# A change to a kernel

A Trainium2 kernel in raw Bass for eight cores. Each change is traced through the code before it is run; then its result is given, and at the end why.

## The inputs

The reference program's inputs, by name, type and shape, before any split over the cores:

~~~text
L0_attn_x: float32 [16, 2048, 1024]
L0_attn_conv_w: float32 [1024, 7]
L0_attn_norm1_w: float32 [1024]
L0_attn_norm2_w: float32 [1024]
L0_attn_Wdecay: float32 [1024, 1024]
L0_attn_bdecay: float32 [1024]
L0_attn_Wgate: float32 [1024, 1024]
L0_attn_bgate: float32 [1024]
L0_attn_state_scale: float32 []
L0_attn_Wk: float32 [1024, 256]
L0_attn_M: float32 [256, 256]
L0_attn_Wmem: float32 [256, 1024]
L0_attn_mem_scale: float32 []
L0_attn_Wc: float32 [3072, 1024]
L0_attn_bc: float32 [1024]
L0_attn_Wup: float32 [1024, 4096]
L0_attn_Wg: float32 [1024, 4096]
L0_attn_Wdown: float32 [4096, 1024]
L0_ffn_gate_W: float32 [1024, 8]
L0_ffn_W1: float32 [8, 1024, 512]
L0_ffn_b1: float32 [8, 512]
L0_ffn_W2: float32 [8, 512, 1024]
L0_ffn_b2: float32 [8, 1024]
L0_ffn_Ws1: float32 [1024, 512]
L0_ffn_bs1: float32 [512]
L0_ffn_Ws2: float32 [512, 1024]
L0_ffn_bs2: float32 [1024]
L0_ffn_route_scale: float32 []
~~~

## The kernel

This version passes the check below. Parts that the changes do not touch are left out, as marked.

~~~python
import numpy as np
from collections import Counter
from contextlib import ExitStack
import concourse.bass as bass
import concourse.mybir as mybir
from concourse.bass_utils import run_bass_kernel_spmd
F32 = mybir.dt.float32
BF16 = mybir.dt.bfloat16
I32 = mybir.dt.int32
AF = mybir.ActivationFunctionType
ALU = mybir.AluOpType
AX = mybir.AxisListType
P = 128
T = 2048
NSEQ = 2
D = 1024
DC = D // P
FT = 512
NF = T // FT
NTILE = T // P
TPF = FT // P
DM = 256
DF = 4096
E = 8
H = 512
HP = 8
NT = NSEQ * NTILE
NB = NSEQ * NF
FC = DF // P
NCH = 24
RING = 5
KB = 1024
TJ = NTILE * 2 + 7
NJ = NSEQ * TJ
TJ4 = (TJ + 3) // 4 * 4
SB0 = 16512
ROUTE_AT = 4
ROUTE_STEPS = 15
RANK_AT = ROUTE_AT + 3
TOK_AT = ROUTE_AT + ROUTE_STEPS
SUM_AT = TJ + 5
UNITS = [("zz", 0), ("zz", 1), ("zz", 2), ("k", 0), ("zz", 3), ("zz", 4), ("h2", 0), ("zz", 5), ("h2", 1),
         ("zz", 6), ("zz", 7)]
MIX = [(0, 0, 16), (1, 0, 10), (0, 16, 18), (1, 10, 18), (2, 0, 18), (3, 0, 9), (3, 9, 18)]
LOC_AT = {2: (0, 0), 3: (0, 2), 5: (1, 0), 6: (1, 2)}
NXG = 4
IN_TURN = [(tt, step) for tt in range(TPF) for step in range(5)]
SKEWED = sorted(IN_TURN, key=lambda p: (2 * p[0] + p[1], p[0]))
class Waits:
    def __init__(self, eng):
        self.eng = eng
        self.seen = {}
    def wait_ge(self, sem, value):
        if value > self.seen.get(sem.name, 0):
            self.eng.wait_ge(sem, value)
            self.seen[sem.name] = value
class Chain:
    def __init__(self, w, sem):
        self.w = w
        self.sem = sem
        self.n = 0
    def step(self, inst):
        self.n += 1
        inst.then_inc(self.sem, 1)
    def sync(self):
        if self.n:
            self.w.wait_ge(self.sem, self.n)
class Region:
    def __init__(self, nc, base):
        self.nc = nc
        self.at = base
    def take(self, name, shape, dt=F32):
        size = 2 if dt == BF16 else 4
        n = size * int(np.prod(shape[1:]))
        t = self.nc.alloc_sbuf_tensor_at(name, list(shape), dt, offset=self.at)
        self.at += (n + 31) // 32 * 32
        assert self.at <= 229344, (name, self.at)
        return t
def build():
    nc = bass.Bass("TRN2", target_bir_lowering=False)
    def din(name, shape, dt=F32):
        return nc.dram_tensor(name, list(shape), dt, kind="ExternalInput").ap()
    x_in = din("x", [NSEQ, T, D])
    y_out = nc.dram_tensor("y", [NSEQ, T, D], F32, kind="ExternalOutput").ap()
    Wdecay = din("Wdecay", [D, D]); Wgate = din("Wgate", [D, D])
    Wk = din("Wk", [D, DM]); M_i = din("M", [DM, DM]); Wmem = din("Wmem", [DM, D])
    Wc = din("Wc", [3 * D, D])
    Wg = din("Wg", [D, DF]); Wup = din("Wup", [D, DF]); Wdown = din("Wdown", [DF, D])
    W1 = din("W1", [E, D, H]); W2 = din("W2", [E, H, D])
    Ws1 = din("Ws1", [D, H]); Ws2 = din("Ws2", [H, D])
    gateW = din("gateW", [D, E])
    n1w_i = din("n1w_c", [P, DC]); n2w_i = din("n2w_c", [P, DC])
    bd_i = din("bd_c", [P, DC]); bg_i = din("bg_c", [P, DC])
    cw_i = din("cw_cols", [P, DC * 7])
    bc_i = din("bc_all", [P, D]); bs1_i = din("bs1_c", [P, 4])
    b1_i = din("b1z", [P, H]); b2_i = din("b2s", [E + 1, D])
    ss_i = din("ss", [P, 1]); ms_i = din("ms", [P, 1]); rs_i = din("rs", [P, 1])
    def scratch(name, shape, dt):
        return nc.dram_tensor(name, shape, dt, kind="Internal").ap()
    scr_w = scratch("scr_w", [NCH, P, 4096], BF16)
# ... lines 101 to 107 left out
    def const(name, a):
        return nc.inline_tensor(np.ascontiguousarray(a, dtype=np.float32), name).ap()
# ... lines 110 to 112 left out
    prow_i = const("prow_i", np.tile(np.arange(P) - P, (P, 1)))
    wrev_i = const("wrev_i", np.tile(np.arange(E, 0, -1), (P, 1)))
    mask_i = const("mask_i", np.tile(np.arange(E * NTILE) % NTILE > 0, (P, 1)))
    full_i = const("full_i", np.tile(np.arange(2 * NTILE) * P, (P, 1)))
    jrow_i = const("jrow_i", np.tile(np.arange(TJ4), (P, 1)))
    es = ExitStack()
    with es:
        def sem(name):
            return es.enter_context(nc.semaphore(name))
        keep = Region(nc, SB0)
        eye_f = keep.take("eye_f", [P, P])
        at_eye = keep.at
        eye_b = keep.take("eye_b", [P, P], BF16)
        eye_s = keep.take("eye_s", [P, 1, 32])
# ... lines 127 to 133 left out
        carA = keep.take("carA", [P, DC]); carC = keep.take("carC", [P, DC])
        at_st = keep.at
        S1c = keep.take("S1c", [P, NT]); R1c = keep.take("R1c", [P, NT])
        NMSc = keep.take("NMSc", [P, NT]); NMRc = keep.take("NMRc", [P, NT])
# ... lines 138 to 140 left out
        ve = keep.take("ve", [P, 2, TPF]); neghalf = keep.take("neghalf", [P, TPF])
        at_gt = keep.at
        tri = keep.take("tri", [P, P], BF16); ones_p = keep.take("ones_p", [P, P], BF16)
        gateW_b = keep.take("gateW_b", [P, DC, E], BF16)
# ... lines 145 to 148 left out
        GT = Region(nc, at_gt).take("GT", [E + 1, 8 * P], BF16)
        assert at_gt + 2 * KB <= keep.at
        TOK = [keep.take(f"TOK{s}", [P, TJ], I32) for s in range(NSEQ)]
        rt = Region(nc, at_st)
        DST = [rt.take(f"DST{s}", [P, TJ], I32) for s in range(NSEQ)]
        assert rt.at <= at_st + 4 * 4 * NT
        bs1c = keep.take("bs1c", [P, 4]); b2s = keep.take("b2s", [E + 1, D], BF16)
        b1z = keep.take("b1z", [P, H], BF16)
# ... lines 157 to 160 left out
        TE = [keep.take(f"TE{s}", [P, TJ4], I32) for s in range(NSEQ)]
        GF = [keep.take(f"GF{s}", [P, NTILE, E + 1], BF16) for s in range(NSEQ)]
        mvo = keep.take("mvo", [P, 2, 2]); ro = keep.take("ro", [P, 2, 1]); nmo = keep.take("nmo", [P, 2, 1])
        top = keep.at
        ab = Region(nc, top)
        WdV = ab.take("WdV", [P, DC, D], BF16); WgV = ab.take("WgV", [P, DC, D], BF16)
        at_wk = ab.at
        WkV = ab.take("WkV", [P, DC, DM], BF16)
        diags = ab.take("diags", [P, DC * 7, 32], BF16)
        ab.at = max(ab.at, top + 50 * KB)
        at_wc = ab.at
        Wc1V = ab.take("Wc1V", [P, DC, D], BF16); Wc2V = ab.take("Wc2V", [P, DC, D], BF16)
        at_y = ab.at
        YV = ab.take("YV", [P, 2, D], BF16)
        bcb = ab.take("bcb", [P, D])
        at_tmp = ab.at
        hT = ab.take("hT", [P, DC, HP + FT], BF16)
        dk = [ab.take(f"dk{i}", [P, 1 + FT]) for i in range(2)]
# ... lines 179 to 184 left out
        stT = ab.take("stT", [P, DC, FT], BF16)
        at_h2 = ab.at
        h2 = ab.take("h2", [P, TPF, D], BF16)
        h2Tst = ab.take("h2Tst", [P, DC, FT], BF16)
        XT = Region(nc, ab.at).take("XT", [P, DC, DM], BF16)
        hn = ab.take("hn", [P, TPF, D], BF16)
        at_xr = ab.at
        xr = ab.take("xr", [P, 8, D])
        WmV = ab.take("WmV", [P, 2, D], BF16); M_b = ab.take("M_b", [P, 2, DM], BF16)
        Wc3V = Region(nc, at_h2).take("Wc3V", [P, DC, D], BF16)
        rg = Region(nc, top)
        ring = [rg.take(f"ring{i}", [P, 4096], BF16) for i in range(RING)]
        h2Tin = [rg.take(f"h2Tin{i}", [P, DC, FT], BF16) for i in range(2)]
        assert h2Tin[1] is not None and top + 48 * KB <= at_wc
        at_g = rg.at
        gT = rg.take("gT", [P, FC, FT], BF16)
        at_z = rg.at
        zb = rg.take("zb", [P, TPF, D]); xb = rg.take("xb", [P, 2, D])
        at_s = rg.at
        slu = [rg.take(f"slu{i}", [P, FT]) for i in range(2)]
        xnr = rg.take("xnr", [P, TPF, D], BF16)
        xnT = rg.take("xnT", [P, DC, FT], BF16)
        at_b = rg.at
        xg = [rg.take(f"xg{i}", [P, D], BF16) for i in range(NXG)]
        at_c = rg.at
        Ws1V = rg.take("Ws1V", [P, DC, H], BF16)
        xs = [rg.take(f"xs{i}", [P, DC, FT], BF16) for i in range(2)]
        at_p = rg.at + 2 * KB
        page_at = [at_p + 8 * KB * i for i in range(4)]
        page_at += [top + 40 * KB, top + 48 * KB]
        page_at += [top + 8 * KB * i for i in (2, 3, 4, 0, 1)]
        page_at += [at_g + 16 * KB, at_g + 24 * KB] + [at_z + 8 * KB * i for i in range(3)]
        page = [Region(nc, a).take(f"page{i}", [P, E * H], BF16) for i, a in enumerate(page_at)]
        rt = Region(nc, at_g)
        hsT = [rt.take(f"hsT{i}", [P, 4, FT], BF16) for i in range(4)]
        rt = Region(nc, at_s)
        xgT = [rt.take(f"xgT{i}", [P, DC, P], BF16) for i in range(2)]
        yev = [rt.take(f"yev{i}", [P, D]) for i in range(2)]
        Ws2V = rt.take("Ws2V", [P, 4, D], BF16)
        assert rt.at <= at_b
        rt = Region(nc, at_c)
        yb1 = [rt.take(f"yb1_{i}", [P, D]) for i in range(3)]
        yb2 = [rt.take(f"yb2_{i}", [P, D]) for i in range(2)]
        at_hg = rt.at
        hg = rt.take("hg", [P, H], BF16)
        hgT = rt.take("hgT", [P, 4, P], BF16)
        x1b = rt.take("x1b", [P, D])
        assert rt.at <= at_p
        yb1L = [Region(nc, page_at[3 + i]).take(f"yb1L_{i}", [P, D]) for i in range(5)]
        yb2L = [Region(nc, page_at[3 + i] + 4 * KB).take(f"yb2L_{i}", [P, D]) for i in range(5)]
        Ws1L = Region(nc, page_at[2]).take("Ws1L", [P, DC, H], BF16)
        xsL = [Region(nc, page_at[i]).take(f"xsL{i}", [P, DC, FT], BF16) for i in range(2)]
        x1L = [Region(nc, at_c + 4 * KB * i).take(f"x1L_{i}", [P, D]) for i in range(5)]
        xsP = Region(nc, page_at[4]).take("xsP", [P, DC, FT], BF16)
        rt = Region(nc, at_c)
        sc = rt.take("sc", [P, NTILE, E]); oh1 = rt.take("oh1", [P, NTILE, E]); oh2 = rt.take("oh2", [P, NTILE, E])
        t1 = rt.take("t1", [P, NTILE, E]); t2 = rt.take("t2", [P, NTILE, E])
        m1 = rt.take("m1", [P, NTILE, 1]); m2 = rt.take("m2", [P, NTILE, 1]); mx = rt.take("mx", [P, NTILE, 1])
        picks = rt.take("picks", [P, E, NTILE], BF16)
        rk = rt.take("rk", [P, 2, E * NTILE]); cum = rt.take("cum", [P, E, NTILE]); base = rt.take("base", [P, E, NTILE])
        over = rt.take("over", [P, E, NTILE]); nt = rt.take("nt", [P, E, 1]); incl = rt.take("incl", [P, E, 1])
        past = rt.take("past", [P, TJ4, E]); tj = rt.take("tj", [P, TJ4])
        assert rt.at <= at_c + 8 * KB
        rt = Region(nc, at_c)
        onp = rt.take("onp", [P, 2 * NTILE, P], BF16)
# ... lines 250 to 253 left out
        dest = rt.take("dest", [P, TJ]); spare = rt.take("spare", [P, TJ]); held = rt.take("held", [P, TJ])
        assert rt.at <= at_hg
        pp = [es.enter_context(nc.psum_tensor(f"pp{i}", [P, 1024], F32)) for i in range(4)]
        def bank(b):
            return pp[b // 2][:, (b % 2) * FT:(b % 2 + 1) * FT]
        def bankb(b, half_):
            return bank(b).bitcast(BF16)[:, half_ * FT:(half_ + 1) * FT]
        pairs = (pp[2], pp[3])
        def half(ap, hh):
            return ap[:, hh * FT:(hh + 1) * FT]
        def rows(dram, G):
            return dram[G // NTILE, (G % NTILE) * P:(G % NTILE + 1) * P, :]
        def kcn(dram):
            return dram.rearrange("(c p) n -> p c n", p=P)
        def pen(dram):
            return dram.rearrange("e p n -> p e n")
# ... lines 270 to 272 left out
        N_EYE = 1 + 1 + 2 + 1 + 2 + 1
        N_SETUP = N_EYE + 1 + 1
# ... lines 275 to 292 left out
        gu_acc = sem("gu_acc"); silu_ready = sem("silu_ready"); ff_ready = sem("ff_ready")
        down_acc = sem("down_acc"); z_added = sem("z_added")
        mix_in = [sem(f"mix_in{i}") for i in range(TPF)]; xres_in = [sem(f"xres_in{i}") for i in range(2)]
        varz_ready = sem("varz_ready"); rz_ready = sem("rz_ready"); varx_ready = sem("varx_ready")
        x1_ready = sem("x1_ready"); rx_ready = sem("rx_ready"); xn_ready = sem("xn_ready")
        x1_out = [sem(f"x1_out{i}") for i in range(TPF)]
        xnrow_out = [sem(f"xnrow_out{i}") for i in range(TPF)]
        xnT_acc = sem("xnT_acc"); xnT_ready = sem("xnT_ready"); xnT_ready_dve = sem("xnT_ready_dve"); xnT_out = sem("xnT_out")
        logit_acc = sem("logit_acc"); lg_ready = sem("lg_ready"); score_ready = sem("score_ready")
        picks_ready = sem("picks_ready"); gf_ready = sem("gf_ready")
        rank_acc = sem("rank_acc"); rank_copied = sem("rank_copied"); slots_ready = sem("slots_ready")
        ones_ready = sem("ones_ready"); tok_acc = sem("tok_acc"); tok_ready = sem("tok_ready")
        cast_e = sem("cast_e")
        w1_in = sem("w1_in"); w2_in = sem("w2_in")
        ws1_in = sem("ws1_in"); ws2_in = sem("ws2_in"); xs_in = [sem(f"xs_in{i}") for i in range(NF)]
        sh1_acc = sem("sh1_acc"); hs_ready = sem("hs_ready"); sh2_acc = sem("sh2_acc")
        gt_acc = sem("gt_acc"); gt_ready = sem("gt_ready")
        xg_in = [sem(f"xg_in{i}") for i in range(NXG)]
        t1_acc = sem("t1_acc"); xgT_ready = sem("xgT_ready"); h_acc = sem("h_acc"); gelu_ready = sem("gelu_ready")
        t2_acc = sem("t2_acc"); hgT_ready = sem("hgT_ready"); y_acc = sem("y_acc"); y_copied = sem("y_copied")
        y_st = [sem(f"y_st{i}") for i in range(2)]
        yb_in = [sem(f"yb_in{i}") for i in range(3)]; ybL_in = [sem(f"ybL_in{i}") for i in range(5)]
        sum1_ready = sem("sum1_ready"); sum2_ready = sem("sum2_ready"); varo_ready = sem("varo_ready")
        ro_ready = sem("ro_ready"); normed_ready = sem("normed_ready")
        x1b_in = sem("x1b_in")
        out_ready = sem("out_ready"); out_ready_pool = sem("out_ready_pool")
        y_out_done = [sem(f"y_out_done{i}") for i in range(3)]; y_out_doneL = [sem(f"y_out_doneL{i}") for i in range(5)]
        def chunk_freed(w, n):
            b, r = n // NCH, n % NCH
            if r < 16:
                w.wait_ge(gu_acc, 2 * (FC * b + 4 * (r // 2) + 3) + 1 + r % 2)
            else:
                w.wait_ge(down_acc, 32 * b + 4 * (r - 16) + 4)
        def x1_landed(w):
            for i in range(TPF):
                w.wait_ge(x1_out[i], 16 * NB)
        def xnrows_landed(w, b):
            for i in range(TPF):
                w.wait_ge(xnrow_out[i], 16 * b)
        def by_dve(i):
            return i < NTILE or i % 4 == 3
        def added(w, i):
            n = sum(by_dve(k) == by_dve(i) for k in range(i + 1))
            w.wait_ge(out_ready if by_dve(i) else out_ready_pool, n)
        def x1_in(w, q):
            w.wait_ge(x_land[q % 5], 16 * (NT // 8 + q // 5 + 1))
        def sum_bufs(i):
            if i < NTILE:
                return yb1[i % 3], yb2[i % 2], yb_in[i % 3], 32 * (i // 3 + 1)
            q = i - NTILE
            return yb1L[q % 5], yb2L[q % 5], ybL_in[q % 5], 32 * (q // 5 + 1)
        def sum_pair(i):
            return pp[3] if i < NTILE or i % 2 == 0 else pp[2]
        def sync_program(sp):
            w = Waits(sp)
            def load_x(G):
                sp.dma_start(out=xr[:, G % 8], in_=rows(x_in, G)).then_inc(x_land[G % 8], 16)
            def store_h2T(F):
                w.wait_ge(h2T_ready, DC * (F + 1))
                sp.dma_start(out=scr_h2T[F], in_=h2Tst[:]).then_inc(h2T_out, 16)
            def load_h2T(b):
                w.wait_ge(h2T_out, 16 * (b + 1))
                if b >= 2:
                    w.wait_ge(gu_acc, 2 * FC * (b - 1))
                else:
                    w.wait_ge(conv_acc, 2 * NB)
                    w.wait_ge(k_acc, 2 * NB)
                if b == 1:
                    w.wait_ge(comb_acc, 2 * NT)
                sp.dma_start(out=h2Tin[b % 2][:], in_=scr_h2T[b]).then_inc(h2Tin_in[b % 2], 16)
            def load_chunk(n):
                if n < 4:
                    w.wait_ge(zz_acc, 2 * DC * NB)
                elif n < RING:
                    w.wait_ge(conv_acc, 2 * NB)
                    w.wait_ge(k_acc, 2 * NB)
                else:
                    chunk_freed(w, n - RING)
                w.wait_ge(cast_out, 16 * NCH)
                sp.dma_start(out=ring[n % RING][:], in_=scr_w[n % NCH]).then_inc(ring_in[n % RING], 16)
# ... lines 373 to 398 left out
            def load_page(i):
                w.wait_ge(cast_e, 16 * 18)
                sp.dma_start(out=page[i][:], in_=scr_e[i]).then_inc(w1_in if i < 8 else w2_in, 16)
            def load_xs(b, dst):
                w.wait_ge(xnT_out, 16 * (b + 1))
                sp.dma_start(out=dst, in_=scr_xnT[b]).then_inc(xs_in[b % NF], 16)
            def store_xnT(b):
                w.wait_ge(xnT_ready, DC * (b + 1) if b < NB - 1 else DC * b + 4)
                if b == NB - 1:
                    w.wait_ge(xnT_ready_dve, 4)
                sp.dma_start(out=scr_xnT[b], in_=xnT[:]).then_inc(xnT_out, 16)
# ... lines 410 to 440 left out
            for i in range(2):
                w.wait_ge(x1_out[i], 16 * NB)
            w.wait_ge(xn_ready, NT - 2)
            load_page(13)
            w.wait_ge(sh1_acc, 12)
            load_page(4)
            w.wait_ge(x1_ready, NT)
            load_page(15)
            x1_landed(w)
            w.wait_ge(xn_ready, NT)
            load_page(14)
            store_xnT(NB - 1)
            w.wait_ge(h_acc, RANK_AT)
            w.wait_ge(logit_acc, NB)
            w.wait_ge(xnT_out, 16 * NB)
            sp.dma_start(out=Ws2V[:], in_=scr_e[17].rearrange("p (c n) -> p c n", c=4)).then_inc(ws2_in, 16)
            def load_sum(i):
                s, t = i // NTILE, i % NTILE
                y1, y2, landed, _ = sum_bufs(i)
                last = (s + 1) * TJ
                for k in range(2):
                    w.wait_ge(y_st[k], 16 * ((last + 1 - k) // 2))
                if s == 0:
                    w.wait_ge(tok_ready, 2)
                    if i >= 3:
                        w.wait_ge(y_out_done[i % 3], 16 * (i // 3))
                    if i >= 2:
                        w.wait_ge(sum2_ready, i - 1)
                else:
                    w.wait_ge(h_acc, NJ)
                    if t >= 5:
                        w.wait_ge(y_out_doneL[t % 5], 16 * (t // 5))
                for k, y in enumerate((y1, y2)):
                    sp.dma_start(out=y[:], in_=scr_y[s][k * T + t * P:k * T + (t + 1) * P, :]).then_inc(landed, 16)
            def load_x1(i):
                if i < NTILE:
                    if i:
                        added(w, i - 1)
                    sp.dma_start(out=x1b[:], in_=rows(scr_x1, i)).then_inc(x1b_in, 16)
                else:
                    q = i - NTILE
                    if q >= 5:
                        added(w, i - 5)
                    sp.dma_start(out=x1L[q % 5][:], in_=rows(scr_x1, i)).then_inc(x_land[q % 5], 16)
            def store_out(i):
                added(w, i)
                done = y_out_done[i % 3] if i < NTILE else y_out_doneL[(i - NTILE) % 5]
                sp.dma_start(out=rows(y_out, i), in_=sum_bufs(i)[0][:]).then_inc(done, 16)
# ... lines 489 to 517 left out
        def gpsimd_program(pool):
# ... lines 519 to 536 left out
            def cast_chunk(r):
                if r < 16:
                    j, src = r // 2, (Wg, Wup)[r % 2]
                    out = scr_w[r].rearrange("p (c n) -> p c n", c=DC)
                    pool.dma_start(out=out, in_=kcn(src[:, j * FT:(j + 1) * FT])).then_inc(cast_out, 16)
                else:
                    dh, q = (r - 16) // 4, (r - 16) % 4
                    out = scr_w[r].rearrange("p (c n) -> p c n", c=DC)
                    pool.dma_start(out=out, in_=kcn(Wdown[q * 1024:(q + 1) * 1024, dh * FT:(dh + 1) * FT])
                                   ).then_inc(cast_out, 16)
            def halo(F):
                if F:
                    w.wait_ge(conv_acc, 2 * F)
                if F % NF:
                    w.wait_ge(hT_ready, DC * F)
                    pool.tensor_copy(hT[:, :, 0:HP], hT[:, :, FT:FT + HP]).then_inc(halo_ready, 1)
                else:
                    pool.memset(hT[:, :, 0:HP], 0.0).then_inc(halo_ready, 1)
            def block_rstd(F):
                s = slice(F * TPF, (F + 1) * TPF)
                w.wait_ge(var_ready, F + 1)
                own.step(pool.tensor_scalar_add(ve[:, 0], mv[:, :, 1], 1e-11))
                own.step(pool.tensor_scalar_add(ve[:, 1], mv[:, :, 1], 1e-5))
                own.sync()
                pool.tensor_tensor(S1c[:, s], ve[:, 0], neghalf[:], ALU.pow)
                pool.tensor_tensor(R1c[:, s], ve[:, 1], neghalf[:], ALU.pow).then_inc(rstd_ready, 1)
# ... lines 563 to 594 left out
            def gather_x(n):
                s = n // TJ
                w.wait_ge(tok_ready, s + 1)
                xnrows_landed(w, NF * (s + 1))
                if n >= NXG:
                    w.wait_ge(t1_acc, n - NXG + 1)
                pool.indirect_dma_start(
                    out=xg[n % NXG][:], out_offset=None, in_=scr_xn[s],
                    in_offset=bass.IndirectOffsetOnAxis(ap=TOK[s][:, n % TJ:n % TJ + 1], axis=0)
                ).then_inc(xg_in[n % NXG], 16)
            def after(b, tt, step):
                G = b * TPF + tt
# ... lines 607 to 624 left out
            for b in range(NB + 1):
# ... lines 626 to 630 left out
                for tt in range(TPF):
                    G = b * TPF + tt
                    if b:
                        w.wait_ge(x1_out[tt], 16 * b)
                    else:
                        w.wait_ge(h2_ready, NT)
                        for i in range(4):
                            w.wait_ge(mix_out[i], 16 * NB)
                    pool.dma_start(out=zb[:, tt], in_=rows(scr_mix, G)).then_inc(mix_in[tt], 16)
                    if tt < 2:
                        pool.dma_start(out=xb[:, tt], in_=rows(x_in, G)).then_inc(xres_in[tt], 16)
                if 1 <= b <= 5:
                    for i in range(6 + 2 * b, 8 + 2 * b):
                        cast_page(i)
                if b == NB - 1:
                    for n in range(NXG):
                        gather_x(n)
            last_row = pool.to_reg(2 * T - 1)
            def scatter_y(n):
                s = n // TJ
                w.wait_ge(y_copied, 2 * (n + 1))
                pool.indirect_dma_start(
                    out=scr_y[s], out_offset=bass.IndirectOffsetOnAxis(ap=DST[s][:, n % TJ:n % TJ + 1], axis=0),
                    in_=yev[n % 2][:], in_offset=None, bounds_check=last_row, oob_is_err=False).then_inc(y_st[n % 2], 16)
            def sum_scale(i):
                sl = i % 2
                w.wait_ge(varo_ready, i + 1)
                own.step(pool.tensor_scalar_add(ro[:, sl], mvo[:, sl, 1:2], 1e-5))
                own.sync()
                own.step(pool.tensor_tensor(ro[:, sl], ro[:, sl], neghalf[:, 0:1], ALU.pow))
                own.step(pool.tensor_scalar_mul(nmo[:, sl], mvo[:, sl, 0:1], -1.0))
                own.sync()
                pool.tensor_tensor(nmo[:, sl], nmo[:, sl], ro[:, sl], ALU.mult).then_inc(ro_ready, 1)
            def add_x1(i):
                q = i - NTILE
                y1 = sum_bufs(i)[0]
                w.wait_ge(normed_ready, i + 1)
                x1_in(w, q)
                pool.tensor_tensor(y1[:], y1[:], x1L[q % 5][:], ALU.add).then_inc(out_ready_pool, 1)
            for n in range(NJ):
                if n >= 2:
                    scatter_y(n - 2)
                if n + NXG < NJ:
                    gather_x(n + NXG)
# ... lines 675 to 683 left out
        def tensor_program(pe):
            w = Waits(pe)
            def turn_rows(src, b0, p):
                for ci in range(2):
                    for tt in range(TPF):
                        c = 2 * p + ci
                        i = pe.transpose(bankb(b0, ci)[:, tt * P:(tt + 1) * P], src[:, tt, c * P:(c + 1) * P],
                                         eye_b[:])
                return i
            def turn_x(F):
                w.wait_ge(hn_ready, TPF * (F + 1))
                for p in range(4):
                    b0 = (2, 3, 0, 1)[p]
                    if F >= 1:
                        w.wait_ge(sig_ready, 2 * DC * F)
                    if F == 1:
                        w.wait_ge(Y_ready, 4)
                    turn_rows(hn, b0, p).then_inc(xT_acc, 1)
            def turn_h2(F, q, b0s):
                w.wait_ge(h2_ready, TPF * (F + 1))
                for k, b0 in enumerate(b0s):
                    turn_rows(h2, b0, 2 * q + k).then_inc(h2T_acc, 1)
            def pair_emptied(F, u):
                if u < 0:
                    return
                kind, c = UNITS[u]
                if kind == "zz":
                    w.wait_ge(sig_ready, 2 * (F * DC + c) + 2)
                elif kind == "k":
                    w.wait_ge(kT_ready, 2 * (F + 1))
                elif F:
                    w.wait_ge(h2T_ready, DC * (F - 1) + 4 * c + 4)
                else:
                    pair_emptied(F, u - 2)
# ... lines 718 to 733 left out
            def mix(F, tt, k0, k1):
                G = F * TPF + tt
# ... lines 736 to 741 left out
                for kc in range(k0, k1):
# ... lines 743 to 749 left out
                    for hh in range(2):
                        i = pe.matmul(half(pt, hh), lhs, half(rhs, hh), start=(kc == 0), stop=(kc == 17))
                        if kc == 17:
                            i.then_inc(comb_acc, 1)
# ... lines 754 to 809 left out
            def turn_xn(b):
                w.wait_ge(xn_ready, TPF * (b + 1))
                w.wait_ge(z_added, 8 * (b + 1))
                for p in range(4):
                    turn_rows(xnr, 4 + p, p).then_inc(xnT_acc, 1)
            def logits(b):
                w.wait_ge(gateW_in, 16)
                if b < NB - 1:
                    w.wait_ge(xnT_ready, DC * (b + 1))
                else:
                    w.wait_ge(xnT_ready, DC * b + 4)
                    w.wait_ge(xnT_ready_dve, 4)
                for tt in range(TPF):
                    for kc in range(DC):
                        i = pe.matmul(bank(7)[:, tt * E:(tt + 1) * E], xnT[:, kc, tt * P:(tt + 1) * P],
                                      gateW_b[:, kc, :], start=(kc == 0), stop=(kc == DC - 1))
                i.then_inc(logit_acc, 1)
            def rank(s, b0):
                w.wait_ge(picks_ready, s + 1)
                w.wait_ge(route_in, 64)
                for k, tab in enumerate((tri, ones_p)):
                    i = pe.matmul(bank(b0)[:, k * P:(k + 1) * P], tab[:], picks[:].rearrange("p e t -> p (e t)"),
                                  start=True, stop=True)
                i.then_inc(rank_acc, 1)
            def fill_slots(s, b0):
                w.wait_ge(ones_ready, s + 1)
                for kt in range(2 * NTILE):
                    i = pe.matmul(bank(b0)[:, 0:3 * TJ], onp[:, kt], ont[:, kt].rearrange("p a j -> p (a j)"),
                                  start=(kt == 0), stop=(kt == 2 * NTILE - 1))
                i.then_inc(tok_acc, 1)
            w.wait_ge(h2T_ready, DC * (NB - 1))
            for b in range(NB):
# ... lines 842 to 845 left out
                for fc in range(FC):
                    N = b * FC + fc
# ... lines 848 to 888 left out
            def free(value):
                pe.free_register(pe.get_value_cache().lookup(value).val)
            raw = [pe.alloc_register(f"ex{i}") for i in range(4)]
            expert = {}
            def shared_in(b, wv, src, hcs=range(4)):
                w.wait_ge(ws1_in, 16 if b < NF else 32)
                w.wait_ge(xs_in[b % NF], 16 * (b // NF + 1))
                w.wait_ge(ff_ready, FC * NB)
                for hc in hcs:
                    if 4 * b + hc >= 2:
                        w.wait_ge(hs_ready, 4 * b + hc - 1)
                    for kc in range(DC):
                        i = pe.matmul(bank(2 + hc % 2), wv[:, kc, hc * P:(hc + 1) * P], src[:, kc, :],
                                      start=(kc == 0), stop=(kc == DC - 1))
                    i.then_inc(sh1_acc, 1)
            def turn_gates(s, h):
                w.wait_ge(gf_ready, s + 1)
                w.wait_ge(hs_ready, 4 * NF if s == 0 else 4 * (NF + 2 * h + 1))
                for t in range(8):
                    i = pe.transpose(bank(2).bitcast(BF16)[0:E + 1, t * P:(t + 1) * P], GF[s][:, 8 * h + t, :], eye_b[:])
                i.then_inc(gt_acc, 1)
            def shared_out(i):
# ... lines 911 to 917 left out
                elif i == NTILE + 1:
                    w.wait_ge(y_copied, 2 * NJ)
                elif i > 0:
                    w.wait_ge(sum1_ready, 2 * i)
                for hh in range(2):
                    pe.matmul(half(pt, hh), GT[:, t * P:(t + 1) * P], half(b2s, hh), start=True, stop=False)
                    for hc in range(4):
                        j = pe.matmul(half(pt, hh), hsT[b % NF][:, hc, tt * P:(tt + 1) * P], half(Ws2V[:, hc], hh),
                                      start=False, stop=(hc == 3))
                    j.then_inc(sh2_acc, 1)
            def turn_in(n):
                w.wait_ge(xg_in[n % NXG], 16 * (n // NXG + 1))
                if n >= 1:
                    w.wait_ge(xgT_ready, n)
                for c in range(DC):
                    i = pe.transpose(bank(0).bitcast(BF16)[:, c * P:(c + 1) * P], xg[n % NXG][:, c * P:(c + 1) * P], eye_b[:])
                i.then_inc(t1_acc, 1)
            def hidden(n):
# ... lines 936 to 944 left out
                if n == 0:
                    w.wait_ge(w1_in, 16 * 8)
                pe.matmul(bank(1), eye_b[:, bass.ds(v, 1)].to_broadcast([P, P]), b1z[:], start=True, stop=False)
                free(v * 2 + at_eye)
                for kc in range(DC):
                    i = pe.matmul(bank(1), xgT[n % 2][:, kc, :], page[kc][:, bass.ds(v * H, H)],
                                  start=False, stop=(kc == DC - 1))
                    free(v * H * 2 + page_at[kc])
                i.then_inc(h_acc, 1)
            def turn_hidden(n):
                w.wait_ge(gelu_ready, n + 1)
                if n >= 1:
                    w.wait_ge(hgT_ready, n)
                else:
                    w.wait_ge(hs_ready, 4 * NF)
                for hc in range(4):
                    i = pe.transpose(bankb(3, 0)[:, hc * P:(hc + 1) * P], hg[:, hc * P:(hc + 1) * P], eye_b[:])
                i.then_inc(t2_acc, 1)
            def expert_out(n):
                v = expert.pop(n)
                w.wait_ge(hgT_ready, n + 1)
                if n >= 1:
                    w.wait_ge(y_copied, 2 * n)
                if n == 0:
                    w.wait_ge(w2_in, 16 * 8)
                    w.wait_ge(xnT_ready, DC * (NB - 1) + 4)
                for hh in range(2):
                    for hc in range(4):
                        i = pe.matmul(half(pp[2], hh), hgT[:, hc, :], page[8 + 2 * hc + hh][:, bass.ds(v * FT, FT)],
                                      start=(hc == 0), stop=(hc == 3))
                        free(v * FT * 2 + page_at[8 + 2 * hc + hh])
# ... lines 976 to 1019 left out
        def vector_program(v):
# ... lines 1021 to 1036 left out
            own.sync()
            v.tensor_tensor(diags[:], *bass.broadcast_tensor_aps(eye_s[:], cw_c[:].rearrange("p (n o) -> p n o", o=1)),
                            ALU.mult).then_inc(dve_setup, 1)
            def row_stats(G):
                tt = G % TPF
                w.wait_ge(x_land[G % 8], 16 * (G // 8 + 1))
                for hh in range(2):
                    own.step(v.bn_stats(bns[:, tt, hh], half(xr[:, G % 8], hh)))
                own.sync()
                if tt == 0 and G:
# ... lines 1047 to 1052 left out
            def block_stats(F):
                s = slice(F * TPF, (F + 1) * TPF)
                w.wait_ge(rstd_ready, F + 1)
                own.step(v.tensor_scalar_mul(S1c[:, s], S1c[:, s], float((1 + 1e-6) ** -0.5)))
                own.step(v.scalar_tensor_tensor(NMRc[:, s], mv[:, :, 0], -1.0, R1c[:, s], ALU.mult, ALU.mult))
                own.sync()
                v.scalar_tensor_tensor(NMSc[:, s], mv[:, :, 0], -1.0, S1c[:, s],
                                       ALU.mult, ALU.mult).then_inc(stats_ready, 1)
            def decay(F, c):
                N = F * DC + c
# ... lines 1063 to 1083 left out
            for F in range(NB):
# ... lines 1085 to 1093 left out
                for tt in range(TPF):
                    G = F * TPF + tt
# ... lines 1096 to 1102 left out
                    for hh in range(2):
                        w.wait_ge(comb_acc, 2 * G + hh + 1)
                        v.scalar_tensor_tensor(half(xr[:, G % 8], hh), half(pairs[tt % 2], hh), NMRc[:, G:G + 1],
                                               half(xr[:, G % 8], hh), ALU.add, ALU.add).then_inc(mixed_ready, 1)
                    if tt == 0 and F + 1 < NB:
                        for k in range(2, TPF):
# ... lines 1109 to 1111 left out
            def finish(b, tt, step):
                G = b * TPF + tt
                seq, g = G // NTILE, G % NTILE
                own.sync()
                if step == 0:
                    w.wait_ge(z_added, 8 * (b + 1))
                    for hh in range(2):
                        own.step(v.bn_stats(bns[:, tt, hh], half(zb[:, tt], hh)))
                    own.sync()
                    v.bn_aggr(mvz[:, tt], bns[:, tt]).then_inc(varz_ready, 1)
# ... lines 1122 to 1128 left out
                elif step == 3:
                    w.wait_ge(x1_ready, G + 1)
                    for hh in range(2):
                        own.step(v.bn_stats(bns[:, tt, hh], half(zb[:, tt], hh)))
                    own.sync()
                    v.bn_aggr(mvx[:, tt], bns[:, tt]).then_inc(varx_ready, 1)
# ... lines 1135 to 1142 left out
            def take_logits(b):
                w.wait_ge(logit_acc, b + 1)
                if b == NF:
                    w.wait_ge(score_ready, 1)
                k = b % NF * TPF
                v.tensor_copy(lg[:, k:k + TPF, :].rearrange("p t e -> p (t e)"),
                              bank(7)[:, 0:TPF * E]).then_inc(lg_ready, 1)
            def spread(a, b_):
                return bass.broadcast_tensor_aps(a, b_)
            def first_best(out, score, best):
                own.sync()
                own.step(v.reduce_max(best[:, :, 0], score[:], axis=AX.X))
                own.sync()
                own.step(v.tensor_tensor(t2[:], *spread(score[:], best[:]), ALU.is_ge))
                own.sync()
                own.step(v.tensor_tensor(t2[:], *spread(t2[:], wrev[:]), ALU.mult))
                own.sync()
                own.step(v.reduce_max(mx[:, :, 0], t2[:], axis=AX.X))
                own.sync()
                own.step(v.tensor_tensor(out[:], *spread(t2[:], mx[:]), ALU.is_ge))
            def slot_of(k, out, oh):
                own.sync()
                own.step(v.tensor_mul(t1[:], oh[:], base[:].rearrange("p e t -> p t e")))
                own.sync()
                own.step(v.reduce_sum(slf[:, k, :, 0], t1[:], axis=AX.X))
                own.sync()
                own.step(v.tensor_copy(out[:], slf[:, k, :, 0]))
# ... lines 1170 to 1265 left out
            for b in range(NB):
                for fc in range(FC):
                    N = b * FC + fc
# ... lines 1269 to 1278 left out
                for dh in range(2):
                    for tt in range(TPF):
                        w.wait_ge(mix_in[tt], 16 * (b + 1))
                        w.wait_ge(down_acc, 32 * b + 16 * dh + 12 + tt + 1)
                        v.tensor_add(half(zb[:, tt], dh), half(zb[:, tt], dh), bank(4 + tt)).then_inc(z_added, 1)
                    if b == NF and dh == 0:
                        for k in range(4, 7):
# ... lines 1286 to 1291 left out
            def take_in(n):
                w.wait_ge(t1_acc, n + 1)
                if n >= 2:
                    w.wait_ge(h_acc, n - 1)
                v.tensor_copy(xgT[n % 2][:].rearrange("p c n -> p (c n)"), bank(0).bitcast(BF16)).then_inc(xgT_ready, 1)
            def summed(i, step):
                s, t, sl = i // NTILE, i % NTILE, i % 2
                y1, y2, landed, count = sum_bufs(i)
                if step == 0:
                    w.wait_ge(landed, count)
                    for hh in range(2):
                        w.wait_ge(sh2_acc, 2 * i + hh + 1)
                        v.scalar_tensor_tensor(half(y1, hh), half(y1, hh), G1[s][:, t], half(sum_pair(i), hh),
                                               ALU.mult, ALU.add).then_inc(sum1_ready, 1)
                    w.wait_ge(sum1_ready, 2 * (i + 1))
# ... lines 1307 to 1317 left out
                else:
                    w.wait_ge(sum2_ready, i + 1)
                    for hh in range(2):
                        own.step(v.bn_stats(bns[:, sl, hh], half(y1, hh)))
                    own.sync()
                    if i >= 2:
# ... lines 1324 to 1350 left out
        def scalar_program(s):
# ... lines 1352 to 1354 left out
            def normed(F):
                for tt in range(TPF):
                    G = F * TPF + tt
                    w.wait_ge(stats_ready, F + 1)
                    if F > 0:
                        w.wait_ge(xT_acc, 4 * F)
                    s.activation(hn[:, tt], xr[:, G % 8], AF.Identity, bias=NMSc[:, G:G + 1],
                                 scale=S1c[:, G:G + 1]).then_inc(hn_ready, 1)
            def take_x(F):
                for c in range(DC):
                    w.wait_ge(xT_acc, 4 * F + c // 2 + 1)
                    w.wait_ge(halo_ready, F + 1)
                    if F > 0:
                        w.wait_ge(scan_ready, DC * F)
                    s.activation(hT[:, c, HP:], bankb((2, 3, 0, 1)[c // 2], c % 2), AF.Identity,
                                 scale=n1w[:, c:c + 1]).then_inc(hT_ready, 1)
            def take_h2(F, q, b0s):
                w.wait_ge(dve_setup, N_SETUP)
                for c in range(4 * q, 4 * q + 4):
                    w.wait_ge(h2T_acc, 4 * F + c // 2 + 1)
                    if F > 0:
                        w.wait_ge(h2T_out, 16 * F)
                    s.activation(h2Tst[:, c], bankb(b0s[c // 2 % 2], c % 2), AF.Identity,
                                 scale=n2w[:, c:c + 1]).then_inc(h2T_ready, 1)
            def scaled_state(F, c):
                N = F * DC + c
                w.wait_ge(scan_ready, N + 1)
                if F > 0:
                    w.wait_ge(comb_acc, 2 * TPF * F)
                s.activation(stT[:, c], st_f[c % 2][:], AF.Identity, scale=sscol[:]).then_inc(st_ready, 1)
            def squared(G):
                for hh in range(2):
                    w.wait_ge(mixed_ready, 2 * G + hh + 1)
                F, tt = G // TPF, G % TPF
                if F > 0:
                    w.wait_ge(h2T_acc, 4 * F)
                elif tt == 0:
                    w.wait_ge(Y_acc, 4)
                s.activation(h2[:, tt], xr[:, G % 8], AF.Square, accum_out=SQc[:, G:G + 1]).then_inc(sq_ready, 1)
            def normed2(G):
                w.wait_ge(r2_ready, G + 1)
                s.activation(h2[:, G % TPF], xr[:, G % 8], AF.Identity, scale=R2c[:, G:G + 1]).then_inc(h2_ready, 1)
# ... lines 1397 to 1401 left out
            for F in range(NB):
                for u, (kind, c) in enumerate(UNITS):
                    b0 = 2 * (u % 2)
                    if kind == "zz":
                        N = F * DC + c
# ... lines 1407 to 1415 left out
                        if c in LOC_AT:
                            q, r0 = LOC_AT[c]
                            w.wait_ge(conv_acc, 2 * F + q + 1)
                            for r in (r0, r0 + 1):
                                s.copy(locT[:, 4 * q + r], bank(4 + r)).then_inc(loc_ready, 1)
                        if c >= 2:
                            scaled_state(F, c - 2)
                    elif kind == "k":
                        for j in range(2):
                            w.wait_ge(k_acc, 2 * F + j + 1)
                            s.copy(kT[:, j], bank(b0 + j)).then_inc(kT_ready, 1)
                    elif F:
                        take_h2(F - 1, c, (b0, b0 + 1))
                scaled_state(F, 6)
                if F == 0:
                    for p in range(4):
                        w.wait_ge(XT_acc, p + 1)
                        s.copy(XT[:, 2 * p:2 * p + 2, :].rearrange("p a b -> p (a b)"),
                               bank((2, 3, 0, 1)[p])).then_inc(XT_ready, 1)
                    for p in range(4):
                        w.wait_ge(Y_acc, p + 1)
                        s.activation(half(YV[:, p // 2], p % 2), bank(4 + p), AF.Identity,
                                     scale=mscol[:]).then_inc(Y_ready, 1)
                scaled_state(F, 7)
                G = F * TPF
# ... lines 1441 to 1453 left out
            def take_xn(b, c):
                w.wait_ge(xnT_acc, 4 * b + c // 2 + 1)
                if b:
                    w.wait_ge(xnT_out, 16 * b)
                s.copy(xnT[:, c], bankb(4 + c // 2, c % 2)).then_inc(xnT_ready, 1)
            def scores(q):
                w.wait_ge(lg_ready, NF * (q + 1))
                if q:
                    w.wait_ge(tok_ready, 1)
                    w.wait_ge(sh1_acc, 4 * NF)
                s.activation(sc[:], lg[:], AF.Sigmoid).then_inc(score_ready, 1)
            for b in range(NB):
                for fc in range(FC):
                    N = b * FC + fc
                    w.wait_ge(gu_acc, 2 * N + 1)
                    if N >= 2:
                        w.wait_ge(ff_ready, N - 1)
                    s.activation(slu[fc % 2][:], bank(2 * (fc % 2)), AF.Silu).then_inc(silu_ready, 1)
                    if b == 0 and fc == 5:
                        take_h2(NB - 1, 0, (4, 5))
                        take_h2(NB - 1, 1, (6, 7))
                    if b and 22 <= fc < 30:
                        take_xn(b - 1, fc - 22)
                if b == NF:
                    scores(0)
            def take_shared(b, hcs=range(4)):
                for hc in hcs:
                    w.wait_ge(sh1_acc, 4 * b + hc + 1)
                    s.activation(hsT[b % NF][:, hc, :], bank(2 + hc % 2), AF.Gelu,
                                 bias=bs1c[:, hc:hc + 1]).then_inc(hs_ready, 1)
            def take_gates(q, h):
                w.wait_ge(gt_acc, 2 * q + h + 1)
                if 2 * q + h:
                    w.wait_ge(sh2_acc, 16 * (2 * q + h))
                s.copy(GT[:], bank(2).bitcast(BF16)[0:E + 1, :]).then_inc(gt_ready, 1)
            def take_y(n):
                if n >= 2:
                    w.wait_ge(y_st[n % 2], 16 * (n // 2))
                if n == 0:
                    xnrows_landed(w, NB)
                for hh in range(2):
                    w.wait_ge(y_acc, 2 * n + hh + 1)
                    s.copy(half(yev[n % 2], hh), half(pp[2], hh)).then_inc(y_copied, 1)
            def take_hidden(n):
                w.wait_ge(t2_acc, n + 1)
                if n >= 1:
                    w.wait_ge(y_acc, 2 * n)
                s.copy(hgT[:].rearrange("p c n -> p (c n)"), bankb(3, 0)).then_inc(hgT_ready, 1)
            def applied(i):
                sl = i % 2
                w.wait_ge(ro_ready, i + 1)
                w.wait_ge(sum2_ready, i + 1)
                y1 = sum_bufs(i)[0]
                s.activation(y1[:], y1[:], AF.Identity, bias=nmo[:, sl], scale=ro[:, sl]).then_inc(normed_ready, 1)
            for b in range(NF):
                take_shared(b)
            for n in range(NJ):
                if n >= 1:
                    take_hidden(n - 1)
                if n >= 2:
                    take_y(n - 2)
                w.wait_ge(h_acc, n + 1)
                w.wait_ge(t2_acc, n)
# ... lines 1517 to 1548 left out
            def _(eng):
                sync_program(eng)
            @block.gpsimd
            def _(eng):
                gpsimd_program(eng)
            @block.tensor
            def _(eng):
                tensor_program(eng)
            @block.vector
            def _(eng):
                vector_program(eng)
            @block.scalar
            def _(eng):
                scalar_program(eng)
    return nc
_nc_cache = None
def kernel(**inputs):
    global _nc_cache
    f32 = np.float32
    def cont(a):
        return np.ascontiguousarray(a, dtype=f32)
# ... lines 1570 to 1572 left out
    aux = {
# ... lines 1574 to 1592 left out
        "bc_all": cont(np.tile(inputs["L0_attn_bc"].reshape(1, D), (P, 1))),
# ... lines 1594 to 1596 left out
        "ss": cont(np.tile(np.reshape(inputs["L0_attn_state_scale"], (1, 1)), (P, 1))),
        "ms": cont(np.tile(np.reshape(inputs["L0_attn_mem_scale"], (1, 1)), (P, 1))),
        "rs": cont(np.tile(np.reshape(inputs["L0_ffn_route_scale"], (1, 1)), (P, 1))),
    }
    if _nc_cache is None:
        _nc_cache = build()
    nc = _nc_cache
# ... lines 1604 to 1611 left out
~~~

## The check

Each version is built for the chip and then run in the instruction-level simulator with its race detector on. The run must end, and the outputs must be finite and agree with the reference within bounds. A version can fail by a data race, a semaphore race, a deadlock, NaN or inf, wrong values, a read of memory that it has not written, or a refusal by the build. The simulator fills memory that was never written with NaN and refuses most reads of bytes that still belong to an earlier tile.

## Change 1, to the kernel above

~~~diff
--- before.py
+++ after.py
@@ -33,7 +33,9 @@
 TJ = NTILE * 2 + 7
 NJ = NSEQ * TJ
 TJ4 = (TJ + 3) // 4 * 4
-SB0 = 16512
+RING_SW = 8192
+SB0 = RING_SW + 128
+NYE = 4
 ROUTE_AT = 4
 ROUTE_STEPS = 15
 RANK_AT = ROUTE_AT + 3
@@ -77,7 +79,7 @@
         assert self.at <= 229344, (name, self.at)
         return t
 def build():
-    nc = bass.Bass("TRN2", target_bir_lowering=False)
+    nc = bass.Bass("TRN2", target_bir_lowering=False, dynamic_dma_scratch_size=RING_SW)
     def din(name, shape, dt=F32):
         return nc.dram_tensor(name, list(shape), dt, kind="ExternalInput").ap()
     x_in = din("x", [NSEQ, T, D])
@@ -204,6 +206,7 @@
         slu = [rg.take(f"slu{i}", [P, FT]) for i in range(2)]
         xnr = rg.take("xnr", [P, TPF, D], BF16)
         xnT = rg.take("xnT", [P, DC, FT], BF16)
+        rg.at += 8 * KB
         at_b = rg.at
         xg = [rg.take(f"xg{i}", [P, D], BF16) for i in range(NXG)]
         at_c = rg.at
@@ -221,6 +224,7 @@
         xgT = [rt.take(f"xgT{i}", [P, DC, P], BF16) for i in range(2)]
         yev = [rt.take(f"yev{i}", [P, D]) for i in range(2)]
         Ws2V = rt.take("Ws2V", [P, 4, D], BF16)
+        yev += [rt.take(f"yev{i}", [P, D]) for i in range(2, NYE)]
         assert rt.at <= at_b
         rt = Region(nc, at_c)
         yb1 = [rt.take(f"yb1_{i}", [P, D]) for i in range(3)]
@@ -310,7 +314,7 @@
         xg_in = [sem(f"xg_in{i}") for i in range(NXG)]
         t1_acc = sem("t1_acc"); xgT_ready = sem("xgT_ready"); h_acc = sem("h_acc"); gelu_ready = sem("gelu_ready")
         t2_acc = sem("t2_acc"); hgT_ready = sem("hgT_ready"); y_acc = sem("y_acc"); y_copied = sem("y_copied")
-        y_st = [sem(f"y_st{i}") for i in range(2)]
+        y_st = [sem(f"y_st{i}") for i in range(NYE)]
         yb_in = [sem(f"yb_in{i}") for i in range(3)]; ybL_in = [sem(f"ybL_in{i}") for i in range(5)]
         sum1_ready = sem("sum1_ready"); sum2_ready = sem("sum2_ready"); varo_ready = sem("varo_ready")
         ro_ready = sem("ro_ready"); normed_ready = sem("normed_ready")
@@ -458,8 +462,8 @@
                 s, t = i // NTILE, i % NTILE
                 y1, y2, landed, _ = sum_bufs(i)
                 last = (s + 1) * TJ
-                for k in range(2):
-                    w.wait_ge(y_st[k], 16 * ((last + 1 - k) // 2))
+                for k in range(NYE):
+                    w.wait_ge(y_st[k], 16 * ((last + NYE - 1 - k) // NYE))
                 if s == 0:
                     w.wait_ge(tok_ready, 2)
                     if i >= 3:
@@ -651,7 +655,7 @@
                 w.wait_ge(y_copied, 2 * (n + 1))
                 pool.indirect_dma_start(
                     out=scr_y[s], out_offset=bass.IndirectOffsetOnAxis(ap=DST[s][:, n % TJ:n % TJ + 1], axis=0),
-                    in_=yev[n % 2][:], in_offset=None, bounds_check=last_row, oob_is_err=False).then_inc(y_st[n % 2], 16)
+                    in_=yev[n % NYE][:], in_offset=None, bounds_check=last_row, oob_is_err=False).then_inc(y_st[n % NYE], 16)
             def sum_scale(i):
                 sl = i % 2
                 w.wait_ge(varo_ready, i + 1)
@@ -1487,13 +1491,13 @@
                     w.wait_ge(sh2_acc, 16 * (2 * q + h))
                 s.copy(GT[:], bank(2).bitcast(BF16)[0:E + 1, :]).then_inc(gt_ready, 1)
             def take_y(n):
-                if n >= 2:
-                    w.wait_ge(y_st[n % 2], 16 * (n // 2))
+                if n >= NYE:
+                    w.wait_ge(y_st[n % NYE], 16 * (n // NYE))
                 if n == 0:
                     xnrows_landed(w, NB)
                 for hh in range(2):
                     w.wait_ge(y_acc, 2 * n + hh + 1)
-                    s.copy(half(yev[n % 2], hh), half(pp[2], hh)).then_inc(y_copied, 1)
+                    s.copy(half(yev[n % NYE], hh), half(pp[2], hh)).then_inc(y_copied, 1)
             def take_hidden(n):
                 w.wait_ge(t2_acc, n + 1)
                 if n >= 1:
~~~

### Trace

1. The hunks in order.
- Constants: `SB0 = 16512` becomes `RING_SW + 128` = 8320, and `NYE = 4` is new.
- `bass.Bass(...)` receives `dynamic_dma_scratch_size=RING_SW`.
- `rg.at += 8 * KB` sits between `xnT` and `at_b`.
- `yev` gains two tiles after `Ws2V`.
- `y_st` becomes four semaphores.
- `load_sum` waits on four counts.
- `scatter_y` indexes `yev` and `y_st` by `n % NYE`.
- `take_y` waits from `n >= NYE` and writes `yev[n % NYE]`.

2. Base address. The old base 16512 is 16384 + 128, so the 128 bytes above the scratch are kept. The Trainium skill's SBUF page gives the scratch as a 16 KiB per-partition carveout for software descriptor rings. The new base 8320 is above 8192. If the keyword really halves the carveout, `eye_f`, at 8320, lies outside it. Everything in `keep` moves down by 8192, and so does `top`. Addresses used in arithmetic, such as `at_eye` and `page_at`, are taken from the regions, so `free(v * 2 + at_eye)` follows them.

3. The later region, relative to `top`. Ring 5 x 8 KiB = 40; `h2Tin` to 56 (`at_g`); `gT` to 88 (`at_z`); `zb` 16 and `xb` 8 to 112 (`at_s`); `slu` 4, `xnr` 8, `xnT` 8 to 132. The new gap brings `at_b` to 140. `xg` runs to 148 (`at_c`), `Ws1V` to 156, `xs` to 172, `at_p` is 174, and four pages end at 206. Before, the end was 198 with `top` 8192 higher. The absolute end is therefore unchanged, and `take` keeps its bound of 229344.

4. The alias region at `at_s`: `xgT` two tiles of 2 KiB, `yev` two of 4 KiB, `Ws2V` 8 KiB, which ends at +20 KiB. Two more `yev` tiles end at +28 KiB, exactly `at_b`. The assertion `rt.at <= at_b` holds with equality. `yev[0]` and `yev[1]` stay at +4 to +12 over `xnr`, and `Ws2V` at +12 to +20 over `xnT`, as their existing waits assume. `yev[2]` and `yev[3]` lie at `top` + 132 to 140, the inserted gap. No printed page or later tile touches that gap: `page_at` uses `top` + 0 to 56, `at_g` + 16 to 32, `at_z` + 0 to 24, and `at_p` upward.

5. Does the gap lie over a tile of the first phase that is still live? The `ab` tiles are laid out from the same `top`, partly from lines left out, so the exact neighbour is unknown. The first write of `yev[2]` is in `take_y(2)`, on ScalarE, after `take_y(0)` has run `xnrows_landed(w, NB)`. Every x1 block by then depends on `zb` loads, which waited for `h2_ready` at NT and for all `mix_out`. The last `h2Tst` store is waited for in `load_h2T` with `h2T_out` at 16 * (b + 1), which is upstream of the last feed-forward block. The first phase is complete.

6. Among the other tiles that slide 8 KiB relative to `ab` are `xg`, `Ws1V`, `xs` and pages 0 to 3. Could an early load hit a live first-phase tile? `load_page` waits for `cast_e` at 16 * 18; in the printed Pool loop the last two casts come at b = 5, after `x1_out` waits for that block. `gather_x` starts at b = NB - 1. `load_xs` waits for `xnT_out`, so at least the first block's normalised rows exist, which again needs `h2_ready` at NT and `mix_out`. That covers `xr` and `hn`. The one first-phase tile with a later user is `h2Tst`, filled at b = 0, fc = 5 and stored by Sync. Its offset depends on the six lines left out after `dk`, and the calls of `load_xs` are left out too. The slid tiles move up, while `h2Tst` stays below `hn` and `xr`. No printed line places a collision there, but this stays partly open.

7. The slots of `yev`. `take_y(0)` to `take_y(3)` write slots 0 to 3 with no `y_st` wait. `take_y(4)` waits `y_st[0]` at 16 * 1, so scatter 0 has landed. `take_y(40)` waits `y_st[0]` at 160, the ten scatters 0, 4, ..., 36. `take_y(77)` waits `y_st[1]` at 16 * 19, the scatters 1, ..., 73. The write of a slot is therefore always behind the full count of its previous scatter.

8. The reader: `scatter_y(n)` waits `y_copied` at 2 * (n + 1), and ScalarE increments it twice per n in program order on completion. The read of `yev[n % NYE]` follows both halves of the copy. Slot and semaphore use the same modulus on both engines.

9. Two DMAs on one semaphore? The Trainium skill's DMA page warns that two in flight on one semaphore may mix their partial increments. Scatter n + 4 cannot be issued before `y_copied` reaches 2 * (n + 5), which `take_y(n + 4)` raises only after scatter n's full 16. One scatter per semaphore is in flight, so no mixing is possible.

10. The `load_sum` counts, with TJ = 39. For s = 0, last = 39: (42, 41, 40, 39) // 4 = 10, 10, 10, 9. Scatters below 39 per slot: 0..36 is 10, 1..37 is 10, 2..38 is 10, 3..35 is 9. For s = 1, last = 78: 81, 80, 79, 78 // 4 = 20, 20, 19, 19, which matches 0..76, 1..77, 2..74, 3..75. All reachable and exact, so neither a missed scatter nor a hang comes from here.

11. More scatters overlap now: up to four rather than two. Do they collide in `scr_y`? Scatter n was already unordered with n - 1, since only n - 2 was waited for. Each uses its own column of `DST`, and rows past `last_row` are dropped by `bounds_check`. The lines filling `DST` are left out, but its intent is one row per pick, and overlapping columns were already concurrent. `scr_y[s]` is per sequence, and its readers wait for all four counts.

12. What did the removed wait also order? `take_y(2)` and `take_y(3)` no longer wait for scatters 0 and 1. PE's `expert_out(n)` waits only `y_copied` at 2 * n, which comes earlier or at the same point. ScalarE waits for less, so no cycle appears. `yb1` in `at_c` and `yb1L` over the pages are still loaded behind the full `y_st` counts.

13. The smaller scratch. The largest printed Pool copies are `cast_chunk` with 1024 runs of 2 KiB, 64 per engine and side. An indirect copy has 128 rows, about 8 per engine. At 16 bytes each, 64 descriptors take 1 KiB against 8 KiB. The Trainium skill's hang page names overflow of the carveout as a hang cause, and it does not say how the ring behaves when several queued copies fill it. One copy fits with much room.

14. Semaphores: two more are taken of the 256 on the core, of which some are reserved. The printed declarations stay under that, though some are left out. Operands of `s.copy` and of the indirect DMA keep their shapes and dtype.

15. Forecast. Slots, counts and byte sums agree everywhere they can be traced. The riskiest new access is the write of `yev[2]` and `yev[3]` in `take_y`; `w.wait_ge(y_st[n % NYE], 16 * (n // NYE))` closes its reuse, and `xnrows_landed(w, NB)` precedes its first use. What remains is the smaller descriptor ring and the tiles that slide over first-phase memory, neither of which shows a failure in printed lines. A pass is expected.

Verdict before the run: it passes the check (chance of passing: 80 in 100).

### Result

The version passed the check.

## Why change 1 passed

A near version failed with a data race:

~~~text
RaceCondition: Single-core race (core 0)
WRITE(yev2_179) without proper synchronization with prior op READ(xnT_147) that updates xnT_out to 128, but this WRITE only waited on xnT_out >= 112. The prior op is SDMA packets on HWDGE queue of SP (qSPDynamicHW) engines 0,1,2,3,4,5,6,7,8,9,10,11,12,13,14,15 (#316 on engine 0).
Prior Instruction I-872 :  SP DMACopy out=[dt.bfloat16@scr_xnT_set+3670016:[[4096, 128], [1, 4096]]] in=[dt.bfloat16@xnT_147_set:[[4096, 128], [1, 4096]]] queue=qSPDynamicHW mode=Copy oob_is_err=True cce_op=AluOpType.bypass single_packet=False ant_dge_precooked=True  update:S[xnT_out]+=16
[cut]
~~~

From that version to this one:

~~~diff
--- before.py
+++ after.py
@@ -223,6 +223,7 @@
         rt = Region(nc, at_s)
         xgT = [rt.take(f"xgT{i}", [P, DC, P], BF16) for i in range(2)]
-        yev = [rt.take(f"yev{i}", [P, D]) for i in range(NYE)]
+        yev = [rt.take(f"yev{i}", [P, D]) for i in range(2)]
         Ws2V = rt.take("Ws2V", [P, 4, D], BF16)
+        yev += [rt.take(f"yev{i}", [P, D]) for i in range(2, NYE)]
         assert rt.at <= at_b
         rt = Region(nc, at_c)
~~~

The easiest thing to break was the placement of the two extra `yev` tiles. Relative to `at_s`, `xnr` holds 4 to 12 KiB, `xnT` 12 to 20 KiB and the inserted gap 20 to 28 KiB. In this version `Ws2V` is taken before `yev += [...]`, so it keeps 12 to 20, and `yev2` and `yev3` fall in the gap. The load of `Ws2V` over `xnT` is held by SP's `w.wait_ge(xnT_out, 16 * NB)`, which is 128, so all eight stores of `xnT` have landed.

The near version took all four `yev` tiles first, which put `yev2` at 12 to 16, over `xnT`. Its message names that pair: WRITE(yev2_179) against the DMA's READ(xnT_147), which raises `xnT_out` to 128, while the writer had waited only for 112. `take_y` waits for `y_st`, `xnrows_landed` and `y_acc`, none of which counts that store; the 112 is likely `take_xn(7)`'s `16 * b`.

The rule comes from the message: a write must be ordered after the DMA still reading those bytes, as by a wait for its full count. Slots and counts also agree: `load_sum` asks for 10, 10, 10, 9 scatters at 39 and 20, 20, 19, 19 at 78. A chip run of either version: not run.

The trace in hindsight. The forecast was right; step 4 decided it by placing `yev[2]` and `yev[3]` in the gap.

False: step 6, "after `x1_out` waits for that block": at b = 5 the count is `16 * b` = 80, blocks 0 to 4. Step 12, "waits only `y_copied` at 2 * n": `expert_out` also waits `hgT_ready`, and at n = 0 `w2_in` and `xnT_ready`.

Step 15 credits the `y_st` wait and `xnrows_landed`; neither covers `xnT`, so the address is the closure.

Step 6 rested on left-out offsets and calls, its "The one first-phase tile" unproven, since `h2` feeds `turn_h2`. Step 11 rested on left-out `DST` lines, step 13 on a guess about ring behaviour. The pass settles steps 6 and 11 for the simulator; the smaller ring on a chip stays open.

To carry over. When extra buffers join an aliased region, recompute each tile's bytes in allocation order and check that the engine writing each tile waits for the last user of the bytes beneath it, including a DMA store that only reads them.
